# A change to a kernel

A Trainium2 kernel in raw Bass. Each change is traced through the code before it is run; then its result is given, and at the end why.

## The inputs

From the reference program:

~~~python
kernel_name = 'mk_decoder_preln_d1_seqx_r4_3ccc3a'
~~~

The reference program's inputs, by name, type and shape:

~~~text
x: float32 [16, 128, 1024]
ctx_4096: float32 [16, 128, 1024]
L0_attn_w_q_down: float32 [1024, 384]
L0_attn_w_q_up_nope: float32 [384, 4096]
L0_attn_w_q_up_rope: float32 [384, 2048]
L0_attn_w_kv_down: float32 [1024, 128]
L0_attn_w_k_rope: float32 [1024, 64]
L0_attn_w_uk: float32 [4096, 128]
L0_attn_w_uv: float32 [4096, 128]
L0_attn_w_out: float32 [4096, 1024]
L0_ffn_k0: bool [1024, 1024]
L0_ffn_s0: float32 []
L0_ffn_k1: bool [1024, 1024]
L0_ffn_s1: float32 []
L0_ffn_k2: bool [1024, 1024]
L0_ffn_s2: float32 []
~~~

## The kernel

This version passes the check below. Parts that the changes do not touch are left out, as marked.

~~~python
from contextlib import ExitStack
import numpy as np
import concourse.bass as bass
from concourse import mybir
F32 = mybir.dt.float32
F32R = mybir.dt.float32r
U8 = mybir.dt.uint8
I32 = mybir.dt.int32
ACT = mybir.ActivationFunctionType
ALU = mybir.AluOpType
AX_X = mybir.AxisListType.X
P = 128
BATCHES, SEQ, D = 16, 128, 1024
TOKENS = BATCHES * SEQ
KT = D // P
HEADS, QL, KVL, DN, DR, DV = 32, 384, 128, 128, 64, 128
# ... lines 17 to 20 left out
PAIR = 2
# ... lines 22 to 25 left out
CPG = CHUNKS // GROUPS
# ... lines 27 to 32 left out
KEYS, UNUSED = 2 * QT * CH, 2 * QT * CH + CH
KV_HI, KV_LO = UNUSED + CH, UNUSED + 2 * CH
KR_HI, KR_LO = UNUSED + 3 * CH, UNUSED + 4 * CH
PACK = KR_LO + CH
def as_f32(ap):
    return ap.bitcast(F32)
def three_passes(pe, out, w_hi, w_lo, x_hi, x_lo, first, last):
    pe.matmul(out, w_hi, x_hi, start=first, stop=False)
    pe.matmul(out, w_hi, x_lo, start=False, stop=False)
    return pe.matmul(out, w_lo, x_hi, start=False, stop=last)
def decoder(nc, a, scratch, out_d):
# ... lines 44 to 46 left out
    STEPS, UNITS, ROPES = 8, 4, CPG
# ... lines 48 to 53 left out
    UK, ITEM_A, ITEM_B = QL, QL + KVL, DV + D
# ... lines 55 to 87 left out
    with ctx:
# ... lines 89 to 91 left out
        def at(offset, name, shape, dt=F32):
            return nc.alloc_sbuf_tensor_at(name, shape, dt, offset=first_byte + offset)
        def home(offset, name, shape, dt=F32):
            return at(HOME + offset, name, shape, dt)
        ident, mask, cos, sin = (at(TABLES + 512 * i, name, [P, SEQ]) for i, name in enumerate(
            ("at_ident", "at_mask", "at_cos", "at_sin")))
        row_stats = at(TABLES + 2560, "at_row_stats", [P, 3, 2, PARTS])
        nmax, sums, rsum = ([row_stats[:, j, i] for i in range(2)] for j in range(3))
        limits = at(TABLES + 2656, "at_limits", [P, 8])
        eps, power = limits[:, 0:1], limits[:, 4:8]
        tok = home(0, "at_tok", [P, CPG, PACK], F32R)
# ... lines 103 to 113 left out
        pT_hi = home(161792, "at_pT_hi", [P, CH], F32R)
        pT_lo = home(163840, "at_pT_lo", [P, CH], F32R)
# ... lines 116 to 120 left out
        uv_hi = at(TABLES + 2048, "ab_uv_hi", [P, DV], F32R)
# ... lines 122 to 177 left out
        turned, value = bank("at_turned"), bank("at_value")
        outb = [bank(f"at_out{i}") for i in range(2)]
        down = [score[:, 2 * i:2 * i + 2].rearrange("p a b s -> p (a b s)") for i in range(2)] + [
            turned[:], value[:], outb[0][:]]
        prep_turned = outb[1]
        cr_turned, cr_out = qbank, [turned, value]
        cr_score, cr_pT = score[:, 0, 0], score[:, 2, 0]
        cr_out_last = down[0]
        ff_turned, ff_lin, ff_out = outb, qbank, [turned, value]
# ... lines 187 to 215 left out
        turn_ready, pT_hi_done, pT_lo_done = sem("at_turn_ready"), sem("at_pT_hi_done"), sem("at_pT_lo_done")
        value_ready, val_hi_done, val_lo_done = (sem(f"at_{n}") for n in ("value_ready", "val_hi_done", "val_lo_done"))
# ... lines 218 to 275 left out
        NORMS = list(NORMS_IN_LAST.values()) + [n for b in range(BATCHES) for n in NORMS_IN_CROSS.get(b, ())]
# ... lines 277 to 306 left out
        def opens(m, s, step=0):
            return isinstance(m, int) and (m, s) == (0, step)
        def absorbed(kind, s):
            if kind == "full":
                return ABSORB.get(s)
            return ABSORB[s] if kind == "switch" and s == 0 else None
        def group_of(kind, s):
            return 1 if kind in ("later", "last") or (kind == "switch" and s >= STEPS) else 0
        @block.sync
        def _(sp):
# ... lines 317 to 334 left out
            def load_tokens(c, lo, hi, done):
                sp.dma_start(as_f32(tok[:, c, lo:hi]), tok_d[c][:, lo:hi]).then_inc(done[c], 16)
# ... lines 337 to 372 left out
            def preparation():
# ... lines 374 to 399 left out
                def store_queries(i):
                    sp.wait_ge(tok_lo, 4 * i + QT)
                    sp.dma_start(tok_d[i][:, 0:KEYS], as_f32(tok[:, i, 0:KEYS])).then_inc(cq_out[i], 16)
                def store_keys(i):
# ... lines 404 to 408 left out
                    sp.dma_start(tok_d[i][:, KV_HI:PACK], as_f32(tok[:, i, KV_HI:PACK])).then_inc(key_out[i], 16)
# ... lines 410 to 455 left out
            def full_quad(q):
# ... lines 457 to 465 left out
                if isinstance(q, int):
# ... lines 467 to 481 left out
            def switch_quad(m):
# ... lines 483 to 499 left out
                load_tokens(0, KV_HI, KR_HI, kv_in)
# ... lines 501 to 516 left out
                load_tokens(1, KV_HI, KR_HI, kv_in)
# ... lines 518 to 612 left out
            for t in range(BPC):
                for n, (lo, hi) in enumerate(COLUMNS if t < BPC - 1 else LAST_COLUMNS):
                    cols = slice(lo, hi)
                    sp.wait_ge(ff_summed, 2 * (BPC * c + t) + n + 1)
                    sp.dma_start(out_chunks[c][:, t, cols], ff_x[c % 2][:, t, cols]).then_inc(y_out[c % 2], 16)
# ... lines 618 to 620 left out
        def _(pe):
# ... lines 622 to 644 left out
            def project(i, m, k):
# ... lines 646 to 653 left out
                if m == 0 and s < 2:
                    cols = slice(0, P)
                    pe.wait_ge(prep_turn_hi, hi_at["x", s] + 1)
                    pe.matmul(down[0], w_hi[:, k, cols], x_hi, start=k == 0, stop=False)
                    pe.matmul(down[0], w_lo[:, k, cols], x_hi, start=False, stop=False)
                    pe.wait_ge(prep_turn_taken, lo_at["x", s] + 1)
                    ins = pe.matmul(down[0], w_hi[:, k, cols], x_lo, start=False, stop=False)
                elif m < 4:
                    cols = slice(m * P, (m + 1) * P)
                    ins = three_passes(pe, down[m], w_hi[:, k, cols], w_lo[:, k, cols], x_hi, x_lo,
# ... lines 664 to 666 left out
                        pe.wait_ge(w_lo_done, 2 * (0, 1, 2, 3, 4, 6).index(k) + 2)
                    both = w_hi[:, k, 4 * P:5 * P]
                    pe.matmul(down[m], both, x_hi, start=k == 0, stop=False)
                    ins = pe.matmul(down[m], both, x_lo, start=False, stop=k == KT - 1)
                if k == KT - 1:
                    ins.then_inc(down_ready, 1)
                elif m == 4:
                    ins.then_inc(tile_used, 1)
            def absorb_pair(i, use, taken):
                for h in range(2):
                    if not (isinstance(taken, int) and taken + h <= 0):
                        pe.wait_ge(q_taken, taken + h)
                    at = h * ITEM_A
                    for k in range(QT):
                        ins = pe.matmul(qbank[(use + h) % 2][:, k * P:(k + 1) * P],
                                        ring[i][:, at + k * P:at + (k + 1) * P],
                                        ring[i][:, at + UK:at + UK + KVL], start=True, stop=True)
                    ins.then_inc(ab_mm, 1)
            def absorb_head(i, use, taken):
                for n in range(2):
                    pe.wait_ge(q_taken, taken + n)
                    pe.matmul(qbank[(use + n) % 2][:], ring[i][:, 0:DV], ring[i][:, DV + n * CH:DV + (n + 1) * CH],
                              start=True, stop=True).then_inc(ab_mm, 1)
            def absorb_half(m, s, n, i, use, taken):
                pe.wait_ge(w_lo_done, cuts(m, s, n))
                pe.wait_ge(q_taken, taken)
                low = ring_low[i]
                three_passes(pe, qbank[use % 2][:], uv_hi[:], low[:, 0:DV], proj_hi[:],
                             low[:, DV + n * CH:DV + (n + 1) * CH], True, True).then_inc(ab_mm, 1)
            def latent(u, h, use, taken):
                pair, c = place(2 * u)
                pe.wait_ge(q_taken, taken)
                for k in range(QT):
                    cols = slice(h * QL + k * P, h * QL + (k + 1) * P)
                    ins = three_passes(pe, qbank[use % 2][:], wabs[pair][:, 0, cols], wabs[pair][:, 1, cols],
                                       tok[:, c, CQ_HI + k * CH:CQ_HI + (k + 1) * CH],
                                       tok[:, c, CQ_LO + k * CH:CQ_LO + (k + 1) * CH], k == 0, k == QT - 1)
                ins.then_inc(ql_mm, 1)
            def rope_half(c, half, use, taken):
                pe.wait_ge(q_taken, taken)
                for k in range(QT):
                    cols = slice((2 * k + half) * P, (2 * k + half + 1) * P)
                    ins = three_passes(pe, qbank[use % 2][:], wqr[:, 0, cols], wqr[:, 1, cols],
                                       tok[:, c, CQ_HI + k * CH:CQ_HI + (k + 1) * CH],
                                       tok[:, c, CQ_LO + k * CH:CQ_LO + (k + 1) * CH], k == 0, k == QT - 1)
                ins.then_inc(rope_mm, 1)
            def rope(c, use, taken):
                for half in range(2):
                    rope_half(c, half, use + half, taken + half)
            def scores(m, s, group, taken):
                pair, c = place(s)
                u = s // 2
                if not (isinstance(m, int) and STEPS * m + s == 0):
                    pe.wait_ge(score_taken, STEPS * m + s)
                pe.wait_ge(q_taken, taken)
                if s % UNITS == 0:
                    if group:
                        pe.wait_ge(key_in[c], 2 * 16)
                    pe.wait_ge(qrope_in[c], 64 * (m + s // STEPS + 1))
                if s == UNITS and not group:
                    pe.wait_ge(kr_lo, N)
                    pe.wait_ge(tok_lo, 4 * N)
                keys = compressed[c]
                rope_keys = tok[:, c, KR_HI:KR_HI + 2 * CH].rearrange("p (part t) -> p part t", part=2)
                for bl in range(2):
                    cols = batch_cols(s, bl)
                    for h in range(PAIR):
                        j = bl * PAIR + h
                        pe.matmul(score[:, j], qrope[c][:, pair * PAIR + h, cols], rope_keys[:, :, cols],
                                  start=True, stop=False)
                        ins = pe.matmul(score[:, j, 0], qlat[u % 2][:, h, cols], keys[:, cols], start=False, stop=True)
                ins.then_inc(score_ready, 1)
            def turn(m, s):
                pe.wait_ge(probs_ready, STEPS * m + s + 1)
                for j in range(PARTS):
                    ins = pe.transpose(turned[:, j * SEQ:(j + 1) * SEQ], probs[s % 2][:, j, :], ident[:])
                ins.then_inc(turn_ready, 1)
            def values(m, s, group):
                _, c = place(s)
                if group:
# ... lines 747 to 759 stand in the diff
                for n in range(2):
                    pe.wait_ge(added, 4 * (STEPS * m + s) + 2 * bl + n + 1)
                    for h in range(PAIR):
                        at = slice((bl * PAIR + h) * SEQ, (bl * PAIR + h + 1) * SEQ)
                        cols = slice(h * D + n * CH, h * D + (n + 1) * CH)
                        ins = three_passes(pe, outb[n][:], val_hi[s % 2][:, at], val_lo[s % 2][:, at],
                                           wvo[pair][:, 0, cols], wvo[pair][:, 1, cols],
                                           h == 0, h == PAIR - 1)
                    ins.then_inc(out_ready, 1)
            def preparation():
                pe.wait_ge(eps_set, 1)
                for n in (CH, CH, CH // 2):
                    pe.matmul(qbank[1][:, 0:n], kv_raw[:, 0:P], kv_raw[:, 0:n], start=True, stop=True)
                first = USES_PREPARED
                for i in range(N):
                    for k in range(KT if i < N - 1 else KT - 2):
                        for m in range(5):
                            project(i, m, k)
                            if i and (k, m) == VALUES_BEHIND[i]:
                                turn_kv(i - 1)
                            if m == MEANS_BEHIND[i] and k == SPREAD_AT[i]:
                                spread_means(i)
                            if m == RDEVS_BEHIND[i] and k == SPREAD_AT[i]:
                                spread_rdevs(i)
                        if beside := BESIDE.get((i, k)):
                            what, n = beside
                            if what == "A":
                                pe.wait_ge(ring_in[n], 16)
                                absorb_pair(n, 2 * n, 2 * n - 1)
                            elif what == "B":
                                pe.wait_ge(ring_in[n], 32)
                                absorb_head(n, 4 + 2 * n, 3 + 2 * n)
                            elif what == "rope":
                                pe.wait_ge(wqr_lo, 1)
                                pe.wait_ge(tok_lo, 4 * (N - 2) + QT)
                                rope(0, first, first - 1)
                            else:
                                latent(n // 2, n % 2, first + 2 + n, first + 1 + n)
                for m in range(5):
                    for k in (KT - 2, KT - 1):
                        project(N - 1, m, k)
            def opening():
                first = USES_PREPARED
                pe.wait_ge(down_taken, taken(N - 1, 1))
                pe.wait_ge(tok_lo, 4 * (N - 1))
                pe.wait_ge(kr_lo, N - 1)
                scores(0, 0, 0, first + 4)
                latent(1, 0, first + 4, first + 3)
                latent(1, 1, first + 5, first + 4)
                scores(0, 1, 0, first + 4)
                pe.wait_ge(down_taken, taken(N - 1, 4))
                turn(0, 0)
                pe.wait_ge(tok_lo, 4 * (N - 1) + QT)
                rope_half(1, 0, first + 6, first + 5)
                rope_half(1, 1, first + 7, first + 6)
                turn_kv(N - 1)
                values(0, 0, 0)
                pe.wait_ge(ring_in[0], 48)
                absorb_head(0, first + 8, first + 7)
            def slot(m, s, end, kind, first):
                use = USE[kind]
                if s + 1 < end:
                    turn(m, s + 1)
# ... lines 823 to 828 stand in the diff
                elif s in (0, 2):
                    pe.wait_ge(wvo_in[pair], 16 * (m - QUADS + 1))
                output(m, s, 0)
                u = s // 2 + 2
                if u < end // 2:
                    taken = use[s] - 1
                    if kind in ("switch", "later") and u >= UNITS and s % 2 == 0:
                        pe.wait_ge(wabs_in[place(2 * u)[0]], 16 * (m - QUADS + 2))
# ... lines 837 to 845 stand in the diff
                    absorb_half(m, s, 0, (AHEAD + part[3]) % 2, use[s] + 1, first + use[s])
                output(m, s, 1)
                if s in ROPE_AT and end > STEPS:
                    if kind == "full":
                        pe.wait_ge(wqr_lo, m + 2)
                    else:
                        pe.wait_ge(wqr_in, 16 * (m - QUADS + 2))
                        if kind == "switch":
                            pe.wait_ge(cq_in[ROPE_AT[s]], 16)
                    rope(ROPE_AT[s], use[s] + 1, first + use[s])
                if part:
                    what, _, _, at = part
                    i, bank_use = (AHEAD + at) % 2, use[s] + 1
                    if what == "A":
                        pe.wait_ge(ring_in[i], 16 * (ITEMS // 2 * m + (AHEAD + at) // 2 + 1))
                        absorb_pair(i, bank_use, first + bank_use - 1)
                    else:
                        absorb_half(m, s, 1, i, bank_use + 1, first + bank_use)
            def cross_turn(b):
                pe.wait_ge(cr_hn_ready, b + 1)
                if b == 0:
                    pe.wait_ge(q_taken, first_use_later(LAST) + len(USE["last"]))
                for half in range(2):
                    if b:
                        pe.wait_ge(cr_turn_taken, 2 * b - 1 + half)
                    for j in range(4):
                        k = half * 4 + j
                        ins = pe.transpose(cr_turned[half][:, j * P:(j + 1) * P], cr_hn[b % 2][:, k * P:(k + 1) * P],
                                           ident[:])
                    ins.then_inc(cr_turn_ready, 1)
            def cross_scores(b):
                pe.wait_ge(cr_key_in[b % 4], 16 * (b // 4 + 1))
                for k in range(KT):
                    if k % 4 == 0:
                        pe.wait_ge(cr_turn_taken, 2 * b + k // 4 + 1)
                    ins = pe.matmul(cr_score, cr_qT[b % 2][:, k, :], cr_ctx[b % 4][:, D + k * P:D + (k + 1) * P],
                                    start=k == 0, stop=k == KT - 1)
                ins.then_inc(cr_score_ready, 1)
            def cross_probs(b):
                pe.wait_ge(cr_exp_ready, b + 1)
                if b:
                    pe.wait_ge(cr_pT_taken, b)
                pe.transpose(cr_pT, cr_probs[b % 2][:], ident[:]).then_inc(cr_pT_ready, 1)
            def cross_output(b, n):
                pe.wait_ge(cr_pT_taken, b + 1)
                if n == 0:
                    pe.wait_ge(cr_value_in[b % 4], 16 * (b // 4 + 1))
                if b and (b, n) != (BATCHES - 1, 1):
                    pe.wait_ge(cr_summed, 2 * (b - 1) + n + 1)
                pe.matmul(cr_out_last if (b, n) == (BATCHES - 1, 1) else cr_out[n][:], cr_weights[b % 2][:], cr_ctx[b % 4][:, n * CH:(n + 1) * CH],
                          start=True, stop=True).then_inc(cr_out_ready, 1)
            def feed_turn(c, t, half):
                pe.wait_ge(ff_hn_ready, BPC * c + t + 1)
                if c == 0 and t == 0:
                    pe.wait_ge(added, 4 * ALL_STEPS + 2)
                if t:
                    pe.wait_ge(ff_turn_lo, 2 * BPC * c + 2 * (t - 1) + half + 1)
                for j in range(4):
                    k = half * 4 + j
                    ins = pe.transpose(ff_turned[half][:, j * P:(j + 1) * P], normed(c, t)[:, k * P:(k + 1) * P], ident[:])
                ins.then_inc(ff_turn_ready, 1)
            def cross():
                for b in range(BATCHES):
                    cross_scores(b)
                    if b + 2 < BATCHES:
                        cross_turn(b + 2)
                    if b == BATCHES - 2:
                        for half in range(2):
                            feed_turn(0, b - FIRST_TILE, half)
                    if b:
                        cross_output(b - 1, 0)
                    if b == BATCHES - 1:
                        for half in range(2):
                            feed_turn(0, b - FIRST_TILE, half)
                    cross_probs(b)
                    if b:
                        cross_output(b - 1, 1)
                    if FIRST_TILE <= b < BATCHES - 2:
                        for half in range(2):
                            feed_turn(0, b - FIRST_TILE, half)
# ... lines 926 to 994 left out
        def _(act):
# ... lines 996 to 1024 left out
            def query(i, m):
                act.wait_ge(scaled, 5 * i + m + 1)
                act.activation(tok[:, i % CPG, CQ_HI + m * CH:CQ_HI + (m + 1) * CH], out_of(i, m)[:],
# ... lines 1028 to 1039 left out
            def rope_keys(i):
                act.wait_ge(rot_ready, i + 1)
                act.activation(tok[0:DR, i % CPG, KR_HI:KR_HI + CH], rot_of(i)[:], ACT.Copy)
                act.activation(tok[DR:P, i % CPG, KR_HI:KR_HI + CH], rot_of(i)[:], ACT.Copy).then_inc(kr_hi, 1)
            def kv_values(i):
                act.wait_ge(prep_turn_ready, turn_at["kv", i] + 1)
                act.activation(tok[:, i % CPG, KV_HI:KV_HI + CH], prep_turned[:], ACT.Copy).then_inc(prep_turn_hi, 1)
# ... lines 1047 to 1051 left out
            def take_head(h, use, part):
                for n in range(2):
                    at = h % 2 * D + n * CH
                    act.wait_ge(ab_mm, part + n + 1)
                    act.activation(wvo[h // 2][:, 0, at:at + CH], qbank[(use + n) % 2][:], ACT.Copy).then_inc(ab_hi, 1)
# ... lines 1057 to 1064 left out
            def rope(m, c, moved):
                at = ROPES * m + c
                if moved is not None:
                    act.wait_ge(parts_out[1 - c], moved)
                for half in range(2):
                    act.wait_ge(rope_sum, 2 * at + half + 1)
# ... lines 1071 to 1078 left out
            def turn(m, s):
                act.wait_ge(turn_ready, STEPS * m + s + 1)
                act.activation(pT_hi[:], turned[:], ACT.Copy).then_inc(pT_hi_done, 1)
            def values(m, s):
                act.wait_ge(value_ready, STEPS * m + s + 1)
                act.activation(val_hi[s % 2][:], value[:], ACT.Copy).then_inc(val_hi_done, 1)
# ... lines 1085 to 1141 left out
            def opening():
# ... lines 1143 to 1150 left out
                values(0, 0)
                take_head(2, first + 8, 8)
                rope(0, 1, 16)
            def slot(m, s, end, kind, first):
                use = USE[kind]
                if s + 1 < end:
                    turn(m, s + 1)
                part = absorbed(kind, s)
                if part:
                    what, h, ahead, at = part
                    i, count = (AHEAD + at) % 2, 2 * (AHEAD + ITEMS * m + at)
                if part and what == "B":
                    act.wait_ge(ring_in[i], 16 * (ITEMS // 2 * m + (AHEAD + at) // 2 + 1))
# ... lines 1164 to 1166 left out
                if s + 2 < end:
                    exps(m, s + 2)
                if s // 2 + 2 < end // 2:
                    latent(m, s // 2 + 2, s % 2, use[s])
                if s + 1 < end:
                    values(m, s + 1)
# ... lines 1173 to 1176 left out
                if s - 1 in ROPE_AT and end > STEPS:
# ... lines 1178 to 1189 left out
                if s == 0 and kind == "full":
# ... lines 1191 to 1280 left out
        def _(pool):
# ... lines 1282 to 1295 left out
            def query(i, m):
                c = i % CPG
                pool.wait_ge(tok_hi, 4 * i + m + 1)
                pool.tensor_tensor(tok[:, c, CQ_LO + m * CH:CQ_LO + (m + 1) * CH], out_of(i, m)[:],
                                   as_f32(tok[:, c, CQ_HI + m * CH:CQ_HI + (m + 1) * CH]),
# ... lines 1301 to 1304 left out
            def rope_keys_low(i):
                c = i % CPG
                pool.wait_ge(kr_hi, i + 1)
                pool.tensor_tensor(tok[0:DR, c, KR_LO:KR_LO + CH], rot_of(i)[:],
                                   as_f32(tok[0:DR, c, KR_HI:KR_HI + CH]), ALU.subtract).then_inc(kr_lo, 1)
            def cut_half(m, s, n, i):
# ... lines 1311 to 1314 left out
                cols = slice(DV + n * CH, DV + (n + 1) * CH)
                pool.tensor_tensor(low[:, cols], ring[i][:, cols], as_f32(proj_hi[:]), ALU.subtract).then_inc(w_lo_done, 1)
# ... lines 1317 to 1329 left out
            def rope_low(m, c):
                at = ROPES * m + c
                for half in range(2):
                    pool.wait_ge(rope_hi, 2 * at + half + 1)
# ... lines 1334 to 1357 left out
            def slot(m, s, end, kind, first):
                finish = s - 1 in ROPE_AT and end > STEPS
                part = absorbed(kind, s)
# ... lines 1361 to 1363 left out
                if finish:
                    rope_sums(first + USE[kind][s - 1] + 3)
# ... lines 1366 to 1369 left out
                if s + 2 < end and not opens(m, s):
# ... lines 1371 to 1376 left out
                if s == 0 and kind == "full":
                    cut_rope(m + 1)
            for c in range(CPG):
                ins = pool.memset(as_f32(tok[DR:P, c, KR_LO:KR_LO + CH]), 0.0)
# ... lines 1381 to 1433 left out
        def _(dve):
# ... lines 1435 to 1479 left out
            def query(i, m):
                c = i % CPG
                dve.wait_ge(tok_hi, 4 * i + m + 1)
                dve.tensor_tensor(tok[:, c, CQ_LO + m * CH:CQ_LO + (m + 1) * CH], out_of(i, m)[:],
                                  as_f32(tok[:, c, CQ_HI + m * CH:CQ_HI + (m + 1) * CH]),
# ... lines 1485 to 1508 left out
            def kv_values(i):
                c = i % CPG
                dve.wait_ge(prep_turn_hi, hi_at["kv", i] + 1)
                dve.tensor_tensor(tok[:, c, KV_LO:KV_LO + CH], prep_turned[:],
                                  as_f32(tok[:, c, KV_HI:KV_HI + CH]), ALU.subtract).then_inc(prep_turn_taken, 1)
            def take_pair(p, use, part):
                for h in range(2):
                    cols = slice(h * QL, (h + 1) * QL)
                    dve.wait_ge(ab_hi, part + h + 1)
                    dve.tensor_tensor(wabs[p][:, 1, cols], qbank[(use + h) % 2][:, 0:QL], as_f32(wabs[p][:, 0, cols]),
                                      ALU.subtract).then_inc(q_taken, 1)
            def take_head(h, use, part):
                for n in range(2):
                    cols = slice(h % 2 * D + n * CH, h % 2 * D + (n + 1) * CH)
                    dve.wait_ge(ab_hi, part + n + 1)
                    dve.tensor_tensor(wvo[h // 2][:, 1, cols], qbank[(use + n) % 2][:], as_f32(wvo[h // 2][:, 0, cols]),
# ... lines 1525 to 1563 left out
            def turn(m, s):
                dve.wait_ge(pT_hi_done, STEPS * m + s + 1)
                dve.tensor_tensor(pT_lo[:], turned[:], as_f32(pT_hi[:]), ALU.subtract).then_inc(pT_lo_done, 1)
            def values(m, s):
                dve.wait_ge(val_hi_done, STEPS * m + s + 1)
                dve.tensor_tensor(val_lo[s % 2][:], value[:], as_f32(val_hi[s % 2][:]),
                                  ALU.subtract).then_inc(val_lo_done, 1)
            def add(m, s, bl, n, g):
# ... lines 1572 to 1574 left out
                at = acc[:, BPC * c + 2 * (s % 2) + bl, n * CH:(n + 1) * CH]
                dve.wait_ge(out_ready, 4 * (STEPS * m + s) + 2 * bl + n + 1)
                dve.tensor_tensor(at, outb[n][:], at, ALU.add).then_inc(added, 1)
# ... lines 1578 to 1622 left out
            def opening():
# ... lines 1624 to 1636 left out
                values(0, 0)
                kv_values(N - 1)
                dve.wait_ge(val_lo_done, 1)
# ... lines 1640 to 1643 left out
            def slot(m, s, end, kind, first):
                use = USE[kind]
                g = group_of(kind, s)
                if s + 1 < end:
                    turn(m, s + 1)
                if s + 2 < end:
# ... lines 1650 to 1655 left out
                if end == STEPS and s in MOMENTS_IN_STEPS:
# ... lines 1657 to 1659 left out
                if s + 2 < end:
                    recip(m, s + 2)
                add(m, s, 0, 1, g)
                if s // 2 + 2 < end // 2:
                    latent(m, s // 2 + 2, s % 2, use[s])
                if s + 1 < end:
                    values(m, s + 1)
# ... lines 1667 to 1670 left out
                if s in ROPE_AT and end > STEPS:
                    c = ROPE_AT[s]
                    rope(m + 1, c, use[s] + 1, 2 * (ROPES * (m + 1) + c))
                if part := absorbed(kind, s):
                    what, h, _, at = part
                    count = 2 * (AHEAD + ITEMS * m + at)
# ... lines 1677 to 1702 left out
            def cross_add(b):
                dve.wait_ge(cr_rtotal_ready, b + 1)
                for n in range(2):
                    cols = slice(n * CH, (n + 1) * CH)
# ... lines 1707 to 1711 left out
                    dve.scalar_tensor_tensor(out=x2_of(b)[:, cols], in0=of, scalar=cr_rtotal[:, b:b + 1],
                                             in1=x1_of(b)[:, cols], op0=ALU.mult, op1=ALU.add).then_inc(cr_summed, 1)
# ... lines 1714 to 1738 left out
            def feed_turn(c, t, half):
                cols = slice(t * P, (t + 1) * P)
                dve.wait_ge(ff_turn_hi, 2 * BPC * c + 2 * t + half + 1)
                dve.tensor_tensor(act_lo[c % 2][half][:, :, cols], ff_turned[half][:].rearrange("p (k s) -> p k s", k=4),
                                  as_f32(act_hi[c % 2][half][:, :, cols]), ALU.subtract).then_inc(ff_turn_lo, 1)
# ... lines 1744 to 1778 left out
            def feed():
                for c in range(CHUNKS):
# ... lines 1781 to 1784 left out
                    for t in range(BPC):
                        last = (c, t) == (CHUNKS - 1, BPC - 1)
                        for n, (lo, hi) in enumerate(LAST_COLUMNS if last else COLUMNS):
                            at = ff_x[c % 2][:, t, lo:hi]
                            dve.wait_ge(ff_out_ready, 2 * BPC * c + 2 * t + n + 1)
                            dve.scalar_tensor_tensor(out=at, in0=ff_out[n % 2][:, 0:hi - lo], scalar=scale[:, 2:3],
                                                     in1=at, op0=ALU.mult, op1=ALU.add).then_inc(ff_summed, 1)
# ... lines 1792 to 1804 left out
def build(nc, a, out):
    def scratch(name, shape):
        return nc.dram_tensor(name, shape, F32, kind="Internal").ap()
# ... lines 1808 to 1830 left out
def kernel(x, ctx_4096, L0_attn_w_q_down, L0_attn_w_q_up_nope, L0_attn_w_q_up_rope, L0_attn_w_kv_down,
# ... lines 1832 to 1857 left out
    a = {name: nc.dram_tensor(f"in_{name}", v.shape, mybir.dt.from_np(v.dtype), kind="ExternalInput").ap()
         for name, v in arrays.items()}
    out = nc.dram_tensor("out", [TOKENS, D], F32, kind="ExternalOutput").ap()
# ... lines 1861 to 1863 left out
~~~

## The check

Each version is built for the chip and then run in the instruction-level simulator with its race detector on. The run must end, and the outputs must be finite and agree with the reference within bounds. A version can fail by a data race, a semaphore race, a deadlock, NaN or inf, wrong values, a read of memory that it has not written, or a refusal by the build. The simulator fills memory that was never written with NaN and refuses most reads of bytes that still belong to an earlier tile.

## Change 1, to the kernel above

~~~diff
--- before.py
+++ after.py
@@ -747,13 +747,18 @@
                     pe.wait_ge(kv_in[c], 16)
                 elif s == UNITS:
                     pe.wait_ge(prep_turn_taken, lo_at["kv", N - 1] + 1)
-                pe.wait_ge(pT_lo_done, STEPS * m + s + 1)
                 for bl in range(2):
                     cols = batch_cols(s, bl)
                     at = slice(bl * PAIR * SEQ, (bl + 1) * PAIR * SEQ)
-                    ins = three_passes(pe, value[:, at], tok[:, c, KV_HI + cols.start:KV_HI + cols.stop],
-                                       tok[:, c, KV_LO + cols.start:KV_LO + cols.stop],
-                                       pT_hi[:, at], pT_lo[:, at], True, True)
+                    kv_hi = tok[:, c, KV_HI + cols.start:KV_HI + cols.stop]
+                    pe.wait_ge(pT_hi_done, STEPS * m + s + 1)
+                    if not (isinstance(m, int) and STEPS * m + s == 0):
+                        pe.wait_ge(val_lo_done, STEPS * m + s)
+                    pe.matmul(value[:, at], kv_hi, pT_hi[:, at], start=True, stop=False)
+                    pe.matmul(value[:, at], tok[:, c, KV_LO + cols.start:KV_LO + cols.stop], pT_hi[:, at],
+                              start=False, stop=False)
+                    pe.wait_ge(pT_lo_done, STEPS * m + s + 1)
+                    ins = pe.matmul(value[:, at], kv_hi, pT_lo[:, at], start=False, stop=True)
                 ins.then_inc(value_ready, 1)
             def output(m, s, bl):
                 pair, _ = place(s)
@@ -823,6 +828,8 @@
                 if s + 2 < end:
                     t = s + 2
                     scores(m, t, group_of(kind, t), first - AFTER[kind] if t < 4 else first + use[2 * (t // 2) - 3] + 1)
+                if s + 1 < end:
+                    values(m, s + 1, group_of(kind, s + 1))
                 pair, _ = place(s)
                 if kind in ("full", "switch"):
                     pe.wait_ge(q_taken, first + (use[0] + 3 if pair else -3))
@@ -837,9 +844,7 @@
                         if kind == "switch":
                             pe.wait_ge(cq_in[place(2 * u)[1]], 16)
                     latent(u, s % 2, use[s], first + taken)
-                if s + 1 < end:
-                    values(m, s + 1, group_of(kind, s + 1))
-                else:
+                if s + 1 == end:
                     cross_turn(1)
                 part = absorbed(kind, s)
                 if part and part[0] == "B":
~~~

### Trace

1. The hunks in order.
   - Hunk 1 (`values`, PE): the single opening wait on `pT_lo_done` is split. The waits are now `pT_hi_done`, then `val_lo_done >= STEPS*m+s` (skipped for int step 0), then two matmuls on `pT_hi`, then `pT_lo_done`, then the `pT_lo` matmul. It touches bank `value`, `pT_hi`, `pT_lo`, and the KV_HI/KV_LO columns of `tok`.
   - Hunk 2 (`slot`, PE): `values(m, s+1)` now stands right after `scores(m, s+2)`.
   - Hunk 3: the old call after `latent` goes, and `cross_turn(1)` runs under `s + 1 == end`.

2. Arithmetic and operands. `three_passes(w_hi, w_lo, x_hi, x_lo)` issued hi·hi, hi·lo, lo·hi. The new order is kv_hi·pT_hi (start), kv_lo·pT_hi, kv_hi·pT_lo (stop): the same three products with the last two swapped, so only the rounding can move. Each output is 256 columns, 1 KiB inside one bank. Half bl=1 opens with `start=True` and clears the bits of the whole bank, but half bl=0 has issued its stop by then and nothing adds to it again. Stationary and moving operands are still F32R SBUF tiles.

3. Could PE overwrite `value` while it is being read? The old `pT_lo_done` wait covered this through DVE order: `turn(s+1)` comes after `values(s)`. The new wait names the reader. DVE `values` increments `val_lo_done` once per step. For step 1 the wait is >=1 (step 0 read), for m=2, s=5 it is >=21 (steps 0..20), and for s=8 with m=0 it is >=8. ACT's read comes earlier in the chain, since DVE `values` waits `val_hi_done >= STEPS*m+s+1`. Both readers are done, so there is neither an overwrite nor a bank collision.

4. Step 0 skips that wait. The bank's earlier user is `down[3]`, which is `value[:]`. In `opening`, `pe.wait_ge(down_taken, taken(N - 1, 4))` stands before `turn(0, 0)`, hence before `values(0, 0)`. The index is the last of the m = 0..4 drains, so it covers m=3 if `taken` counts in that order; its body is left out.

5. Is `pT_hi` ready and safe? ACT `turn` writes `pT_hi` and increments `pT_hi_done`, and the wait count STEPS*m+s+1 matches step s. The next overwrite of `pT_hi` waits for `turn_ready` of step s+1, raised by a PE transpose issued after all matmuls of `values(s)`. The Trainium skill's TensorE page states that MATMULs start and complete in program order, so those reads are over. DVE's next `pT_lo` write waits `pT_hi_done` of that step, further down the same chain.

6. Is `turned` still protected before the next transposes? `turn(m, s+1)` needs DVE to have read `turned` for step s. The wait on `pT_lo_done` remains inside `values(s)`, before its third pass, and `values(s)` still precedes `turn(s+1)` on PE. While DVE reads `turned`, PE now writes `value`, another bank.

7. The second pass reads KV_LO before the `pT_lo_done` wait, so who orders that data?
   - For s == UNITS the line `pe.wait_ge(prep_turn_taken, lo_at["kv", N - 1] + 1)` runs first.
   - For group 1 the visible wait is `kv_in[c]`, ahead of both passes.
   - For step 0 the columns come from DVE `kv_values(N-2)`, which increments `prep_turn_taken`. `turn_kv(N - 1)` runs before `values(0, 0)` and writes the same `prep_turned` bank, so it needs that read finished; its lines are left out. KV_HI comes from ACT ahead of its `turn`, and `pT_hi_done` covers that.

8. Can the earlier call deadlock? In slot s the PE order is: turn(s+1), scores(s+2), values(s+1), output(s,0), latent, output(s,1).
   - `pT_hi_done` for s+1 needs ACT `turn(s+1)`, first in ACT's slot s, fed by the PE turn just issued.
   - `pT_lo_done` needs DVE `turn(s+1)`, first in DVE's slot s.
   - `val_lo_done >= STEPS*m+s+1` needs DVE `values(s)`, which sits in slot s-1 (in `opening` for s=0).
   - DVE's slot s-1 tail needs `out_ready` from `output(s-1, 1)` and rope or absorb results, all issued by PE in slot s-1.
   Trips s=0 (opening values, then values 1), s=4 and s=end-2 give the same picture. None wait for PE work behind the moved call.

9. `kv_in` at the switch. `values(m, 8)` now waits before `output(m, 7, 0)`. If SP waited on that output before loading chunk 0's KV, there would be a cycle. The load needs chunk 0's group-0 users, steps 0..3, long gone. The SP waits around `load_tokens(0, KV_HI, KR_HI, kv_in)` are left out, so no cycle can be derived.

10. Does `output` lose an ordering? It has no `val_lo_done` wait of its own; it waits `added >= 4*step + 2*bl + n + 1`. For step 3, bl=0, n=0 that is 13. The offset matches two starting increments after DVE's `wait_ge(val_lo_done, 1)` in `opening` (the lines are left out), so 13 means add(2, bl=1, n=0) is done. DVE runs `values(3)` within slot 2; the bl=1 adds are in left-out lines, apparently after it. These waits and DVE's order do not change.

11. `val_hi` and `val_lo` have two slots. `values(s+1)` produces data for slot (s+1)%2, last read by `output(s-1, *)`. With s=3, slot 0 was read by outputs of step 2, both issued in PE slot 2, ahead of the new place. `value_ready` therefore still implies those reads are complete.

12. `value_ready` now fires before `output(s,0)` and `latent` of slot s. Does a consumer lean on the old order? ACT `latent` precedes ACT `values`, and later takes wait `ab_mm`. DVE `add` waits `out_ready`. Whether SP reuses memory on `value_ready` is in left-out lines; nothing printed does.

13. The end of the steps. With s+1 == end no `values` call exists and `cross_turn(1)` runs at its old place, with its `q_taken`-related banks untouched. The new waits on `val_lo_done` add no increment; only DVE raises that semaphore and the threshold rises by one per step, so each wait names one increment.

14. Weighing. The riskiest access is the earlier first matmul into `value`, closed by `pe.wait_ge(val_lo_done, STEPS * m + s)`. Next is the KV_LO read ahead of `pT_lo_done`, closed at UNITS by the printed wait; for step 0 this trace only infers that it is closed. Leftover risk lies in unseen SP waits near the switch. The forecast is that the version passes.

Verdict before the run: it passes the check (chance of passing: 85 in 100).

### Result

The version passed the check.

## Why change 1 passed

A near version failed with a data race:

~~~text
PsumBankConflict: PSUM bank conflict (core 0): PE WRITE(at_value) and the earlier DVE READ(at_value) both use PSUM bank 5, partitions 0-31, and nothing orders them: the earlier instruction is DVE instruction #169 and engine PE is only synchronized with DVE instructions through #168.
Prior Instruction I-9680 : DVE TensorTensor wait:S[at_val_hi_done]>=1 out=[dt.float32r@at_val_lo0_74_set:[[512, 128], [1, 512]]] in=[dt.float32@at_value_set:[[512, 128], [1, 512]], dt.float32@at_val_hi0_72_set:[[512, 128], [1, 512]]] op=AluOpType.subtract  update:S[at_val_lo_done]++1
[cut]
~~~

From that version to this one:

~~~diff
--- before.py
+++ after.py
@@ -753,4 +753,6 @@
                     kv_hi = tok[:, c, KV_HI + cols.start:KV_HI + cols.stop]
                     pe.wait_ge(pT_hi_done, STEPS * m + s + 1)
+                    if not (isinstance(m, int) and STEPS * m + s == 0):
+                        pe.wait_ge(val_lo_done, STEPS * m + s)
                     pe.matmul(value[:, at], kv_hi, pT_hi[:, at], start=True, stop=False)
                     pe.matmul(value[:, at], tok[:, c, KV_LO + cols.start:KV_LO + cols.stop], pT_hi[:, at],
~~~

The weak place is bank `value`. The change starts the two `pT_hi` matmuls once `pT_hi_done`, an ACT increment, arrives. Before, the opening wait on `pT_lo_done` also proved that DVE had read the old `value`, because DVE issues `values` for step s before `turn` for step s+1.

The near version differs only in lacking `pe.wait_ge(val_lo_done, STEPS * m + s)` and its condition. Its message names a PE write of `at_value` against an earlier DVE read in bank 5: instruction #169, while PE is synchronized only through #168. That read waits `at_val_hi_done` >= 1 and updates `at_val_lo_done`, so it is the subtraction of step 0. The PE side is likely the first matmul of step 1.

With the line, step 1 waits for `val_lo_done` >= 1, exactly that instruction's increment. Step 0 needs no such wait, since no earlier step has filled the bank. The `down[3]` use of the bank comes before `pe.wait_ge(down_taken, taken(N - 1, 4))`.

The deciding rule is in the message: two engines' accesses to one PSUM bank and quadrant must be ordered. The Trainium skill's PSUM page says the same of the chip.

The trace in hindsight. The forecast was right. Step 3 decided it: it names the lost DVE ordering and the wait that restores it, and the near run shows that hazard at step 0's read. Its counts hold: 1, 21 and 8. Step 10's 13 also recounts, given two starting increments. Step 4 rested on the unseen body of `taken`, step 7 on the unseen lines of `turn_kv`, step 9 on unseen SP waits, step 10 on unseen `add` calls and starting increments, and step 12 on unseen SP lines. The pass settles, in the simulator, the doubts about a cycle at the switch and about KV_LO at step 0.

To carry over. When a matmul group is started before a wait that used to stand in front of it, list every reader of the output bank that the wait ordered, not only the operand it names, and check that a wait that proves each of those reads done now precedes the first matmul.
